# Clock-keeping filler matmuls added to the tensor-engine stages of the linear-attention block

A Trainium2 kernel in raw Bass, reviewed for correctness before it was run.

## The reference

~~~python
import numpy as np
import jax
import jax.numpy as jnp
def _softmax(x, axis=-1):
    return jax.nn.softmax(x, axis=axis)
def _gelu(x):
    return jax.nn.gelu(x, approximate=True)
def _silu(x):
    return jax.nn.silu(x)
def _sigmoid(x):
    return jax.nn.sigmoid(x)
def _layernorm(x, axis=-1, eps=1e-05):
    m = jnp.mean(x, axis=axis, keepdims=True)
    v = jnp.var(x, axis=axis, keepdims=True)
    return (x - m) / jnp.sqrt(v + eps)
def _scatter_add(tgt, idx, src, axis=0):
    return tgt.at[idx].add(src)
def _segment_sum(src, seg, n):
    return jax.ops.segment_sum(src, seg, n)
kernel_name = 'mk_macaron_d2_jaxref_r8_a1fea6'
def setup_inputs(seed: int=0):
    np.random.seed(seed)
    _w = jnp.asarray
    def _L0_attn_setup():
        import jax, jax.numpy as jnp
        import numpy as np
        H = 8
        LN_EPS = 1e-05
        key = jax.random.key(seed)
        ks = jax.random.split(key, 4)
        B, S, D = (4, 256, 128)
        x = jax.random.normal(ks[0], (B, S, D), dtype=jnp.float32)
        sc = 1.0 / np.sqrt(D)
        Wq = jax.random.normal(ks[1], (D, D), dtype=jnp.float32) * sc
        Wk = jax.random.normal(ks[2], (D, D), dtype=jnp.float32) * sc
        Wv = jax.random.normal(ks[3], (D, D * H), dtype=jnp.float32) * sc
        return {'x': x, 'Wq': Wq, 'bq': jnp.zeros((D,), jnp.float32), 'Wk': Wk, 'bk': jnp.zeros((D,), jnp.float32), 'Wv': Wv, 'bv': jnp.zeros((D * H,), jnp.float32), 'gamma': jnp.ones((D,), jnp.float32), 'beta': jnp.zeros((D,), jnp.float32)}
    _L0_attn_in = _L0_attn_setup()
    def _L0_ffn_setup():
        import jax, jax.numpy as jnp
        import numpy as np
        DIM = 128
        def _reference_tuple_inner(x, W_r, W_k, W_v, mu_r, mu_k):
            B, T, C = x.shape
            x_prev = jnp.concatenate([jnp.zeros((B, 1, C), x.dtype), x[:, :-1, :]], axis=1)
            xr = mu_r * x + (1.0 - mu_r) * x_prev
            xk = mu_k * x + (1.0 - mu_k) * x_prev
            r = jax.nn.sigmoid(jnp.einsum('btc,dc->btd', xr, W_r))
            k = jnp.einsum('btc,dc->btd', xk, W_k)
            k_act = jnp.square(jax.nn.relu(k))
            out = r * jnp.einsum('btc,dc->btd', k_act, W_v)
            new_state = x[:, -1, :]
            return (out, new_state)
        key = jax.random.key(seed)
        ks = jax.random.split(key, 6)
        B, T, C = (8, 256, DIM)
        x = jax.random.normal(ks[0], (B, T, C), dtype=jnp.float32)
        s = 1.0 / np.sqrt(C)
        W_r = jax.random.uniform(ks[1], (C, C), jnp.float32, -s, s)
        W_k = jax.random.uniform(ks[2], (C, C), jnp.float32, -s, s)
        W_v = jax.random.uniform(ks[3], (C, C), jnp.float32, -s, s)
        mu_r = jax.random.uniform(ks[4], (C,), jnp.float32)
        mu_k = jax.random.uniform(ks[5], (C,), jnp.float32)
        return {'x': x, 'W_r': W_r, 'W_k': W_k, 'W_v': W_v, 'mu_r': mu_r, 'mu_k': mu_k}
    _L0_ffn_in = _L0_ffn_setup()
    def _L1_attn_setup():
        import jax, jax.numpy as jnp
        import numpy as np
        NUM_HEADS = 8
        BETA_MIN, BETA_MAX = (0.85, 0.999)
        ROPE_BASE = 10000.0
        def _rope_cache(L, d):
            half = d // 2
            inv_freq = 1.0 / ROPE_BASE ** (jnp.arange(half, dtype=jnp.float32) / half)
            freqs = jnp.arange(L, dtype=jnp.float32)[:, None] * inv_freq[None, :]
            return (jnp.cos(freqs), jnp.sin(freqs))
        def _apply_rope(x, cos, sin):
            B, H, L, D = x.shape
            xp = x.reshape(B, H, L, D // 2, 2)
            x1, x2 = (xp[..., 0], xp[..., 1])
            c = cos[None, None]
            s = sin[None, None]
            r1 = x1 * c - x2 * s
            r2 = x2 * c + x1 * s
            return jnp.stack([r1, r2], axis=-1).reshape(B, H, L, D)
        def _delta_scan(q, k, v, alpha, beta):
            B, H, L, Dh = q.shape
            qm = q.transpose(2, 0, 1, 3)
            km = k.transpose(2, 0, 1, 3)
            vm = v.transpose(2, 0, 1, 3)
            am = alpha.transpose(2, 0, 1)
            bm = beta.transpose(2, 0, 1)
            def step(state, inp):
                qt, kt, vt, at, bt = inp
                state = state * bt[..., None, None] + at[..., None, None] * (kt[..., :, None] * vt[..., None, :])
                ot = jnp.einsum('bhd,bhde->bhe', qt, state)
                return (state, ot)
            state0 = jnp.zeros((B, H, Dh, Dh), dtype=q.dtype)
            _, outs = jax.lax.scan(step, state0, (qm, km, vm, am, bm))
            return outs.transpose(1, 2, 0, 3)
        key = jax.random.key(seed)
        B, L, D, H = (2, 256, 128, NUM_HEADS)
        ks = jax.random.split(key, 8)
        scale = np.sqrt(6.0 / (D + D)).astype(np.float32)
        Wq = jax.random.uniform(ks[0], (D, D), jnp.float32, -scale, scale)
        Wk = jax.random.uniform(ks[1], (D, D), jnp.float32, -scale, scale)
        Wv = jax.random.uniform(ks[2], (D, D), jnp.float32, -scale, scale)
        Wo = jax.random.uniform(ks[3], (D, D), jnp.float32, -scale, scale)
        bo = jnp.zeros((D,), jnp.float32)
        Wbeta = jax.random.normal(ks[4], (H, D), jnp.float32) * 0.02
        bbeta = jnp.full((H,), float(np.log(0.97 / 0.03)), jnp.float32)
        Walpha = jax.random.normal(ks[5], (H, D), jnp.float32) * 0.02
        balpha = jnp.zeros((H,), jnp.float32)
        x = jax.random.normal(ks[6], (B, L, D), jnp.float32)
        return {'x': x, 'Wq': Wq, 'Wk': Wk, 'Wv': Wv, 'Wbeta': Wbeta, 'bbeta': bbeta, 'Walpha': Walpha, 'balpha': balpha, 'Wo': Wo, 'bo': bo}
    _L1_attn_in = _L1_attn_setup()
    def _L1_ffn_setup():
        import jax, jax.numpy as jnp
        import numpy as np
        IN_DIM = 128
        HIDDEN = 128
        OUT_DIM = 128
        NUM_EXPERTS = 16
        TOP_K = 2
        ROUTER_TEMP = 1.0
        LN_EPS = 1e-05
        def _layernorm(h, g, b):
            mu = jnp.mean(h, axis=-1, keepdims=True)
            var = jnp.mean(jnp.square(h - mu), axis=-1, keepdims=True)
            return (h - mu) * jax.lax.rsqrt(var + LN_EPS) * g + b
        key = jax.random.key(seed)
        ks = jax.random.split(key, 8)
        s_in = 1.0 / np.sqrt(IN_DIM)
        s_h = 1.0 / np.sqrt(HIDDEN)
        x = jax.random.normal(ks[0], (4, 256, IN_DIM), dtype=jnp.float32)
        Wr = jax.random.uniform(ks[1], (IN_DIM, NUM_EXPERTS), jnp.float32, -s_in, s_in)
        br = jax.random.uniform(ks[2], (NUM_EXPERTS,), jnp.float32, -s_in, s_in)
        W1 = jax.random.uniform(ks[3], (NUM_EXPERTS, IN_DIM, HIDDEN), jnp.float32, -s_in, s_in)
        b1 = jax.random.uniform(ks[4], (NUM_EXPERTS, HIDDEN), jnp.float32, -s_in, s_in)
        g1 = jnp.ones((NUM_EXPERTS, HIDDEN), jnp.float32)
        be1 = jnp.zeros((NUM_EXPERTS, HIDDEN), jnp.float32)
        W2 = jax.random.uniform(ks[5], (NUM_EXPERTS, HIDDEN, OUT_DIM), jnp.float32, -s_h, s_h)
        b2 = jax.random.uniform(ks[6], (NUM_EXPERTS, OUT_DIM), jnp.float32, -s_h, s_h)
        return {'x': x, 'Wr': Wr, 'br': br, 'W1': W1, 'b1': b1, 'g1': g1, 'be1': be1, 'W2': W2, 'b2': b2}
    _L1_ffn_in = _L1_ffn_setup()
    _d = {'L0_attn_x': _L0_attn_in['x'], 'L0_attn_Wq': _L0_attn_in['Wq'], 'L0_attn_bq': _L0_attn_in['bq'], 'L0_attn_Wk': _L0_attn_in['Wk'], 'L0_attn_bk': _L0_attn_in['bk'], 'L0_attn_Wv': _L0_attn_in['Wv'], 'L0_attn_bv': _L0_attn_in['bv'], 'L0_attn_gamma': _L0_attn_in['gamma'], 'L0_attn_beta': _L0_attn_in['beta'], 'L0_ffn_W_r': _L0_ffn_in['W_r'], 'L0_ffn_W_k': _L0_ffn_in['W_k'], 'L0_ffn_W_v': _L0_ffn_in['W_v'], 'L0_ffn_mu_r': _L0_ffn_in['mu_r'], 'L0_ffn_mu_k': _L0_ffn_in['mu_k'], 'L1_attn_Wq': _L1_attn_in['Wq'], 'L1_attn_Wk': _L1_attn_in['Wk'], 'L1_attn_Wv': _L1_attn_in['Wv'], 'L1_attn_Wbeta': _L1_attn_in['Wbeta'], 'L1_attn_bbeta': _L1_attn_in['bbeta'], 'L1_attn_Walpha': _L1_attn_in['Walpha'], 'L1_attn_balpha': _L1_attn_in['balpha'], 'L1_attn_Wo': _L1_attn_in['Wo'], 'L1_attn_bo': _L1_attn_in['bo'], 'L1_ffn_Wr': _L1_ffn_in['Wr'], 'L1_ffn_br': _L1_ffn_in['br'], 'L1_ffn_W1': _L1_ffn_in['W1'], 'L1_ffn_b1': _L1_ffn_in['b1'], 'L1_ffn_g1': _L1_ffn_in['g1'], 'L1_ffn_be1': _L1_ffn_in['be1'], 'L1_ffn_W2': _L1_ffn_in['W2'], 'L1_ffn_b2': _L1_ffn_in['b2']}
    _x0 = _d['L0_attn_x']
    _d['L0_attn_x'] = jax.random.normal(jax.random.fold_in(jax.random.key(seed), 1), (2, 1024, 128), dtype=_x0.dtype)
    del _x0
    return _d
def reference(L0_attn_x, L0_attn_Wq, L0_attn_bq, L0_attn_Wk, L0_attn_bk, L0_attn_Wv, L0_attn_bv, L0_attn_gamma, L0_attn_beta, L0_ffn_W_r, L0_ffn_W_k, L0_ffn_W_v, L0_ffn_mu_r, L0_ffn_mu_k, L1_attn_Wq, L1_attn_Wk, L1_attn_Wv, L1_attn_Wbeta, L1_attn_bbeta, L1_attn_Walpha, L1_attn_balpha, L1_attn_Wo, L1_attn_bo, L1_ffn_Wr, L1_ffn_br, L1_ffn_W1, L1_ffn_b1, L1_ffn_g1, L1_ffn_be1, L1_ffn_W2, L1_ffn_b2):
    def _L0_attn_ref(x, Wq, bq, Wk, bk, Wv, bv, gamma, beta):
        import jax, jax.numpy as jnp
        import numpy as np
        H = 8
        LN_EPS = 1e-05
        B, S, D = x.shape
        dk = D // H
        mu = jnp.mean(x, axis=-1, keepdims=True)
        var = jnp.mean(jnp.square(x - mu), axis=-1, keepdims=True)
        xn = (x - mu) * jax.lax.rsqrt(var + LN_EPS) * gamma + beta
        q = (xn @ Wq + bq).reshape(B, S, H, dk).transpose(0, 2, 1, 3)
        k = (xn @ Wk + bk).reshape(B, S, H, dk).transpose(0, 2, 1, 3)
        v = (xn @ Wv + bv).reshape(B, S, H, D).transpose(0, 2, 1, 3)
        scores = jnp.einsum('bhsd,bhtd->bhst', q, k) / jnp.sqrt(jnp.asarray(dk, x.dtype))
        p = jax.nn.softmax(scores, axis=-1)
        att = jnp.einsum('bhst,bhtd->bhsd', p, v)
        out = att.reshape(S, B, D, H).sum(axis=-1).reshape(B, S, D)
        return out
    def _L0_ffn_ref(x, W_r, W_k, W_v, mu_r, mu_k):
        import jax, jax.numpy as jnp
        import numpy as np
        DIM = 128
        def _reference_tuple_inner(x, W_r, W_k, W_v, mu_r, mu_k):
            B, T, C = x.shape
            x_prev = jnp.concatenate([jnp.zeros((B, 1, C), x.dtype), x[:, :-1, :]], axis=1)
            xr = mu_r * x + (1.0 - mu_r) * x_prev
            xk = mu_k * x + (1.0 - mu_k) * x_prev
            r = jax.nn.sigmoid(jnp.einsum('btc,dc->btd', xr, W_r))
            k = jnp.einsum('btc,dc->btd', xk, W_k)
            k_act = jnp.square(jax.nn.relu(k))
            out = r * jnp.einsum('btc,dc->btd', k_act, W_v)
            new_state = x[:, -1, :]
            return (out, new_state)
        return _reference_tuple_inner(x, W_r, W_k, W_v, mu_r, mu_k)[0]
    def _L1_attn_ref(x, Wq, Wk, Wv, Wbeta, bbeta, Walpha, balpha, Wo, bo):
        import jax, jax.numpy as jnp
        import numpy as np
        NUM_HEADS = 8
        BETA_MIN, BETA_MAX = (0.85, 0.999)
        ROPE_BASE = 10000.0
        def _rope_cache(L, d):
            half = d // 2
            inv_freq = 1.0 / ROPE_BASE ** (jnp.arange(half, dtype=jnp.float32) / half)
            freqs = jnp.arange(L, dtype=jnp.float32)[:, None] * inv_freq[None, :]
            return (jnp.cos(freqs), jnp.sin(freqs))
        def _apply_rope(x, cos, sin):
            B, H, L, D = x.shape
            xp = x.reshape(B, H, L, D // 2, 2)
            x1, x2 = (xp[..., 0], xp[..., 1])
            c = cos[None, None]
            s = sin[None, None]
            r1 = x1 * c - x2 * s
            r2 = x2 * c + x1 * s
            return jnp.stack([r1, r2], axis=-1).reshape(B, H, L, D)
        def _delta_scan(q, k, v, alpha, beta):
            B, H, L, Dh = q.shape
            qm = q.transpose(2, 0, 1, 3)
            km = k.transpose(2, 0, 1, 3)
            vm = v.transpose(2, 0, 1, 3)
            am = alpha.transpose(2, 0, 1)
            bm = beta.transpose(2, 0, 1)
            def step(state, inp):
                qt, kt, vt, at, bt = inp
                state = state * bt[..., None, None] + at[..., None, None] * (kt[..., :, None] * vt[..., None, :])
                ot = jnp.einsum('bhd,bhde->bhe', qt, state)
                return (state, ot)
            state0 = jnp.zeros((B, H, Dh, Dh), dtype=q.dtype)
            _, outs = jax.lax.scan(step, state0, (qm, km, vm, am, bm))
            return outs.transpose(1, 2, 0, 3)
        B, L, D = x.shape
        H = NUM_HEADS
        Dh = D // H
        split = lambda y: y.reshape(B, L, H, Dh).transpose(0, 2, 1, 3)
        q = split(x @ Wq.T)
        k = split(x @ Wk.T)
        v = split(x @ Wv.T)
        cos, sin = _rope_cache(L, Dh)
        q = _apply_rope(q, cos, sin)
        k = _apply_rope(k, cos, sin)
        beta = BETA_MIN + (BETA_MAX - BETA_MIN) * jax.nn.sigmoid(x @ Wbeta.T + bbeta)
        alpha = jax.nn.sigmoid(x @ Walpha.T + balpha)
        beta = beta.transpose(0, 2, 1)
        alpha = alpha.transpose(0, 2, 1)
        out = _delta_scan(q, k, v, alpha, beta)
        out = out.transpose(0, 2, 1, 3).reshape(B, L, D)
        return out @ Wo.T + bo
    def _L1_ffn_ref(x, Wr, br, W1, b1, g1, be1, W2, b2):
        import jax, jax.numpy as jnp
        import numpy as np
        IN_DIM = 128
        HIDDEN = 128
        OUT_DIM = 128
        NUM_EXPERTS = 16
        TOP_K = 2
        ROUTER_TEMP = 1.0
        LN_EPS = 1e-05
        def _layernorm(h, g, b):
            mu = jnp.mean(h, axis=-1, keepdims=True)
            var = jnp.mean(jnp.square(h - mu), axis=-1, keepdims=True)
            return (h - mu) * jax.lax.rsqrt(var + LN_EPS) * g + b
        orig_shape = x.shape[:-1]
        x_flat = x.reshape(-1, x.shape[-1])
        logits = (x_flat @ Wr + br) / max(ROUTER_TEMP, 1e-06)
        probs = jax.nn.softmax(logits, axis=-1)
        topk_w, topk_idx = jax.lax.top_k(probs, TOP_K)
        topk_w = topk_w / jnp.clip(jnp.sum(topk_w, axis=-1, keepdims=True), 1e-09)
        h = jnp.einsum('nc,ech->neh', x_flat, W1) + b1
        h = _layernorm(h, g1, be1)
        h = jax.nn.gelu(h, approximate=False)
        expert_out = jnp.einsum('neh,eho->neo', h, W2) + b2
        sel = jnp.take_along_axis(expert_out, topk_idx[:, :, None], axis=1)
        y_flat = jnp.sum(sel * topk_w[:, :, None], axis=1)
        return y_flat.reshape(*orig_shape, y_flat.shape[-1])
    x = L0_attn_x
    x = x + 0.5 * _L0_ffn_ref(_layernorm(x, axis=-1), L0_ffn_W_r, L0_ffn_W_k, L0_ffn_W_v, L0_ffn_mu_r, L0_ffn_mu_k)
    x = x + _L0_attn_ref(_layernorm(x, axis=-1), L0_attn_Wq, L0_attn_bq, L0_attn_Wk, L0_attn_bk, L0_attn_Wv, L0_attn_bv, L0_attn_gamma, L0_attn_beta)
    x = x + 0.5 * _L0_ffn_ref(_layernorm(x, axis=-1), L0_ffn_W_r, L0_ffn_W_k, L0_ffn_W_v, L0_ffn_mu_r, L0_ffn_mu_k)
    x = x + 0.5 * _L1_ffn_ref(_layernorm(x, axis=-1), L1_ffn_Wr, L1_ffn_br, L1_ffn_W1, L1_ffn_b1, L1_ffn_g1, L1_ffn_be1, L1_ffn_W2, L1_ffn_b2)
    x = x + _L1_attn_ref(_layernorm(x, axis=-1), L1_attn_Wq, L1_attn_Wk, L1_attn_Wv, L1_attn_Wbeta, L1_attn_bbeta, L1_attn_Walpha, L1_attn_balpha, L1_attn_Wo, L1_attn_bo)
    x = x + 0.5 * _L1_ffn_ref(_layernorm(x, axis=-1), L1_ffn_Wr, L1_ffn_br, L1_ffn_W1, L1_ffn_b1, L1_ffn_g1, L1_ffn_be1, L1_ffn_W2, L1_ffn_b2)
    return x
_drawn_inputs = setup_inputs
def setup_inputs(seed=0):
    import zlib
    import numpy as np
    out = dict(_drawn_inputs(seed))
    spreads = {'L0_attn_bq': (0.0, 0.1),
     'L0_attn_bk': (0.0, 2.0),
     'L0_attn_bv': (0.0, 0.1),
     'L0_attn_gamma': (1.0, 0.2),
     'L0_attn_beta': (0.0, 0.1),
     'L1_attn_bbeta': (3.4760987758636475, 0.2),
     'L1_attn_balpha': (0.0, 0.1),
     'L1_attn_bo': (0.0, 2.0),
     'L1_ffn_g1': (1.0, 0.2),
     'L1_ffn_be1': (0.0, 0.432)}
    factors = {'L0_ffn_mu_r': 3.151, 'L1_ffn_b1': 3.164}
    for name, (base, spread) in spreads.items():
        noise = np.random.default_rng([zlib.crc32(name.encode()), seed]).standard_normal(out[name].shape)
        drawn = base * np.exp(spread * noise) if base else spread * noise
        out[name] = jnp.asarray(drawn.astype(out[name].dtype))
    for name, factor in factors.items():
        out[name] = (out[name] * factor).astype(out[name].dtype)
    return out
~~~

## The kernel before

This version passed the check below.

Parts that the change does not touch are left out, as marked.

~~~python
from contextlib import ExitStack
import concourse.bass as bass
from concourse import mybir
F32 = mybir.dt.float32
BF16 = mybir.dt.bfloat16
I32 = mybir.dt.int32
ACT = mybir.ActivationFunctionType
ALU = mybir.AluOpType
AX = mybir.AxisListType
P = 128
B, S = 2, 1024
NT = B * S // P
TB = NT // B
NH, DK = 8, 16
NE = 16
EPS = 1e-5
BETA_MIN, BETA_MAX = 0.85, 0.999
RSQRT_SEED = float(0x5F3759DF)
CLOCK_FILL = 28
PAD = 8
WCOLS = {}
_at = 0
# ... lines 23 to 27 left out
WTOTAL = _at
CCOLS = {}
# ... lines 30 to 33 left out
CTOTAL = _at
RCOLS = {}
# ... lines 36 to 39 left out
RTOTAL = _at
def build(nc, A):
    with ExitStack() as ctx:
        def sb(name, shape, dt=F32):
            return ctx.enter_context(nc.sbuf_tensor(name, shape, dt))
        def sem(name):
            return ctx.enter_context(nc.semaphore(name))
# ... lines 47 to 75 left out
        ps = ctx.enter_context(nc.psum_tensor("ps", [P, 8, 512], F32))
        scratch = nc.dram_tensor("att_parts", [B, 2, NH, 3, DK, S], BF16, kind="Internal").ap()
        n_rows = (2 * S // P + NE - 1) * P
        bias_parts = nc.dram_tensor("bias_parts", [NE, 3, P], BF16, kind="Internal").ap()
        b1_rows = nc.dram_tensor("b1_rows", [NE, P], F32, kind="Internal").ap()
        rows_in = [nc.dram_tensor(f"rows_in{b}", [n_rows, P], F32, kind="Internal").ap() for b in range(B)]
        rows_out = [nc.dram_tensor(f"rows_out{b}", [n_rows, P], F32, kind="Internal").ap() for b in range(B)]
# ... lines 83 to 158 left out
        class Chain:
            def __init__(self, steps):
                self.steps, self.last = steps, 0
        def keep_clock(pe, bank, n):
            for _ in range(n):
                pe.matmul(ps[:, bank, :], zerob[:, 0:P], zerob[:, :], start=True, stop=True)
# ... lines 165 to 180 left out
        def rsqrt(vs, out, v, n, at=12, ti=0):
# ... lines 182 to 185 left out
            for it in range(3):
                yield vs.mark(nc.vector.tensor_tensor(t, y, y, ALU.mult))
                yield vs.mark(nc.vector.tensor_tensor(t, t, hv, ALU.mult))
                yield vs.mark(nc.vector.scalar_tensor_tensor(out=out if it == 2 else y, in0=t, scalar=1.5, in1=y,
                                                       op0=ALU.add, op1=ALU.mult))
        STATS_DONE, VARIANCE_DONE, ROOT_DONE = 20, 7, 8
# ... lines 192 to 196 left out
        def norm_vector_stats(dve, vs, n, half, double, apply=True):
# ... lines 198 to 205 left out
            d, d2, v, v2 = (small[:, i, 0:TB] for i in (4, 5, 6, 7))
            scale, eps = (1.0 + EPS, EPS * EPS / (1.0 + EPS)) if double else (1.0, EPS)
            nc.vector.tensor_tensor(d, me, mo, ALU.subtract)
            nc.vector.scalar_tensor_tensor(out=v2, in0=ve, scalar=P * eps, in1=vo, op0=ALU.add, op1=ALU.add)
# ... lines 210 to 214 left out
            if (n, half) in ROOTS:
# ... lines 216 to 218 left out
                dve.wait_ge(Norm.root, ROOTS.index((n, half)) + 1)
            else:
                yield vs.mark(made)
                yield from rsqrt(vs, r, v, TB)
# ... lines 223 to 238 left out
        def norm_tensor(pe, n, half, groups=(0, 1)):
            pe.wait_ge(n.xl_v, n.applied[half] + 1)
            pe.wait_ge(n.xl_a, n.applied[half] + 1)
            for g in groups:
                if n.turned[half]:
                    pe.wait_ge(n.xt_a if g == 0 else n.xt_v, n.turned[half])
                for j in range(4):
                    ins = pe.transpose(ps[:, n.banks[half][g], j * P:(j + 1) * P], xl[:, TB * half + 4 * g + j, :], cc("ident"))
# ... lines 247 to 264 left out
        def norm_xt_in(n, half, g, permuted):
            turned = ps[:, n.banks[half][g], :]
            return turned.rearrange("c (r j) -> c j r", j=8) if permuted else turned
        def norm_scalar_xt(act, n, half, permuted=False, affine=False):
            act.wait_ge(n.tp, 2 * n.turned[half] + 1)
            if affine:
                ins = nc.scalar.activation(xt_out(half, 0, permuted), norm_xt_in(n, half, 0, permuted), ACT.Identity,
                                           bias=wc("beta"), scale=wc("gamma"))
            else:
                ins = nc.scalar.activation(xt_out(half, 0, permuted), norm_xt_in(n, half, 0, permuted), ACT.Copy)
            ins.then_inc(n.xt_a, 1)
# ... lines 276 to 278 left out
        def norm_vector_xt(dve, n, half, permuted=False, affine=False):
            dve.wait_ge(n.tp, 2 * n.turned[half] + 2)
            if affine:
                ins = nc.vector.tensor_scalar(xt_out(half, 1, permuted), norm_xt_in(n, half, 1, permuted), wc("gamma"),
                                              wc("beta"), ALU.mult, ALU.add)
            else:
                ins = nc.vector.tensor_copy(xt_out(half, 1, permuted), norm_xt_in(n, half, 1, permuted))
            ins.then_inc(n.xt_v, 1)
# ... lines 287 to 371 left out
        NQ = 4
# ... lines 373 to 410 left out
        HEADS = [(b, h) for b in range(B) for h in range(NH)]
        NO = 2 * len(HEADS) // NQ
# ... lines 413 to 415 left out
        STACKED = {1: 4 + 1, 2: 8, 4: 8 + 1, 6: 8}
        PAIRS = (4, 6)
        TURN_AFTER = 2
        BY_PRODUCT = 2
        ROW_BANKS, VALUE_BANK = (0, 1, 3, 3), 3
        RING_FIRST = 18
        RING_SECOND, SECOND_OVER = 37, 26
        RING_OVER = 212
        IN_RING = 6
# ... lines 425 to 444 left out
        NSC = 32 * NO
        FREE_FROM = 216
        def ring_upto(n):
            return paced(n, len(ring))
        def score_bank(n):
            return n % 3 if n < FREE_FROM else (0, 1, 2, 5)[(n - FREE_FROM) % 4]
        def att_tensor_project(pe, n, half):
            pe.wait_ge(n.xt_a, n.turned[half] + 1)
# ... lines 453 to 456 left out
        V_BANKS = (6, 2)
        def att_tensor_qk(pe, half, i, groups=(0, 1)):
# ... lines 459 to 463 left out
            for g in groups:
                ins = pe.matmul(ps[:, (0 if half else 2 * i) + g, :], wc(("att_q", "att_k")[i]),
                                xt[:, half, PAD + 512 * g:PAD + 512 * (g + 1)], start=True, stop=True)
            if 1 in groups:
# ... lines 468 to 477 left out
        Q_PARTS, K_PARTS = (0, 0, 1, 2, 0, 1), (1, 2, 0, 0, 0, 1)
        NSEL = 3 * NQ
        SELECT_BANKS = (2, 3)
# ... lines 481 to 485 left out
        def att_tensor_select(pe, i):
# ... lines 487 to 489 left out
            if i < 2:
                pe.wait_ge(a.r1, 2)
                pe.wait_ge(a.p3, i + 1)
            else:
                pe.wait_ge(a.sel, i - 1)
            for c in range(3):
                one, two = parts[2 * c], parts[2 * c + 1]
                out = ps[32 * c:32 * c + 32, SELECT_BANKS[i % 2], :]
                if one == two:
                    ins = pe.matmul(out, a_sel[:, h, 16:48], a_parts[:, first + one, at:at + 512], start=True, stop=True)
                else:
                    pe.matmul(out, a_sel[:, h, 32:64], a_parts[:, first + one, at:at + 512], start=True, stop=False)
                    ins = pe.matmul(out, a_sel[:, h, 0:32], a_parts[:, first + two, at:at + 512], start=False, stop=True)
# ... lines 503 to 508 left out
        def att_bias(i):
            return wc("bq" if i == 0 else "bk")
        def att_scalar_part1(act, i):
            act.wait_ge(a.raw, i + 1)
# ... lines 513 to 519 left out
        def att_scalar_part2(act, half, i):
            u = 2 * half + i
            act.wait_ge(a.r1, u + 1)
            nc.scalar.activation(part_of(half, 3 * i + 1), a_f1[i] if half else a_r[i], ACT.Copy).then_inc(a.p2, 1)
        def att_vector_rest(dve, half, i):
            u = 2 * half + i
            dve.wait_ge(a.p1, u + 1)
            if half:
                nc.vector.tensor_tensor(a_f1[i], a_f1[i], part_of(1, 3 * i), ALU.subtract).then_inc(a.r1, 1)
            else:
                nc.vector.scalar_tensor_tensor(out=two_banks(a_r[i]), in0=ps[:, 2 * i:2 * i + 2, :], scalar=att_bias(i),
                                               in1=two_banks(part_of(0, 3 * i)), op0=ALU.add, op1=ALU.subtract)\
                    .then_inc(a.r1, 1)
        def att_vector_part3(dve, half, i):
            u = 2 * half + i
            dve.wait_ge(a.r1, u + 1)
            dve.wait_ge(a.p2, u + 1)
            nc.vector.tensor_tensor(part_of(half, 3 * i + 2), a_f1[i] if half else a_r[i], part_of(half, 3 * i + 1),
                                    ALU.subtract).then_inc(a.p3, 1)
        def att_vector_values(dve, half):
# ... lines 540 to 592 left out
        LAST_TURNS = {NO - 2: 4, NO - 1: VALUE_BANK}
        def att_tensor(pe, between, ahead, summed):
            class done:
                ring = 0
            def ring_units(upto):
                while done.ring < upto:
# ... lines 599 to 623 left out
                    elif kind == "row":
# ... lines 625 to 630 left out
                        ins.then_inc(a.mp, 1)
                    else:
                        pe.wait_ge(a.ot_a, o + 1)
                        pe.wait_ge(a.mpu, u - 1)
# ... lines 635 to 641 left out
            def scores(n):
# ... lines 643 to 654 left out
                elif n >= 3:
                    pe.wait_ge(a.ex, n - 2 if n < FREE_FROM + 3 else n - 3)
                pe.matmul(ps[:, score_bank(n), :], a_ks[0:99, b, h0 + h4, i * P:(i + 1) * P],
                          a_qs[0:99, b, h0 + h4, half * 512:(half + 1) * 512], start=True, stop=True).then_inc(a.st, 1)
# ... lines 659 to 668 left out
            def turn_out(o):
                if o == NO - 1:
                    pe.wait_ge(a.ot_v, 1)
                else:
                    pe.wait_ge(a.ot_a, o + 1)
                turned_out(o, LAST_TURNS[o]).then_inc(a.otp, 1)
# ... lines 675 to 693 left out
        def att_vector(dve, vs, between, in_last_octet, copied):
            class done:
                ring = 0
            def ring_units(upto):
                while done.ring < upto:
# ... lines 699 to 714 left out
                    elif kind == "row":
                        dve.wait_ge(a.mp, u + 1)
                        nc.vector.tensor_copy(a_qs[96:99, 0, 2 * k:2 * k + 2, 512:1024], ps[96:99, bank:bank + 2, :]).then_inc(a.mpu, 1)
                    else:
                        dve.wait_ge(a.mp, u + 1)
                        out_scaled(o, bank).then_inc(a.mpu, 1)
# ... lines 721 to 790 left out
        NTL = 2 * S // P + NE - 1
        NGR = (NTL + 3) // 4
        LEAD = 3
# ... lines 794 to 825 left out
        TURN_IN_BANKS = (0, 1)
        HIDDEN_BANKS = (2, 3, 4, 5)
        TURN_BANK, OUT_BANK = 6, 7
        FILL_BANK = 2
# ... lines 830 to 949 left out
        SLOT_DONE = 9
# ... lines 951 to 1021 left out
        def moe_tensor(pe, pair, between):
# ... lines 1023 to 1081 left out
            turn_in(u0)
            keep_clock(pe, HIDDEN_BANKS[3], 2)
            hidden(u0)
            turn_in(u0 + 1)
# ... lines 1086 to 1090 left out
            between(1)
            keep_clock(pe, HIDDEN_BANKS[3], 6)
            pe.wait_ge(pair[1].slot, pair[1].i + 1)
            for u in range(u0, last - LEAD):
# ... lines 1095 to 1107 left out
        def turn_bank(left):
            return TURN_IN_BANKS[0] if left == 2 else TURN_BANK
        def out_bank(left):
            return TURN_IN_BANKS[1] if left == 2 else OUT_BANK
        def moe_scalar(act, pair, between):
            u0 = NGR * pair[0].i
# ... lines 1114 to 1160 left out
        def moe_vector_tiles(dve, vs, pair, slots, behind):
# ... lines 1162 to 1171 left out
                at, pos = place(first)
                k = 4 * (last - first) + tiles_in(last)
                st = t_ss[:, at, pos:pos + k, :]
                v, d = small[:, 19, 0:k], small[:, 15, 0:k]
                nc.vector.scalar_tensor_tensor(out=v, in0=st[:, :, 2], scalar=P * EPS, in1=st[:, :, 5], op0=ALU.add, op1=ALU.add)
                yield vs.mark(nc.vector.tensor_tensor(d, st[:, :, 1], st[:, :, 4], ALU.subtract))
                yield vs.mark(nc.vector.scalar_tensor_tensor(out=d, in0=d, scalar=0.25, in1=d, op0=ALU.mult, op1=ALU.mult))
                yield vs.mark(nc.vector.scalar_tensor_tensor(out=v, in0=v, scalar=1.0 / P, in1=d, op0=ALU.mult, op1=ALU.add))
                yield from rsqrt(vs, t_rs[:, at, pos:pos + k], v, k, at=16, ti=1)
            def scaled(u):
                k = tiles_in(u)
                at, pos = place(u)
                if u >= u0 + 4:
                    dve.wait_ge(t.zt, u - 3)
                nc.vector.tensor_tensor(
                    t_z[:, u % 4, 0:k, :], ps[:, HIDDEN_BANKS[u % 4], 0:P * k].rearrange("p (j f) -> p j f", f=P),
                    bc(t_rs[:, at, pos:pos + k].unsqueeze(2), [P, k, P]), ALU.mult).then_inc(t.z, 1)
            last = u0 + 2 * NGR - 1
            for u in range(u0 - 1, last + 1, 2):
                groups = range(max(u, u0), min(u + 1, last) + 1)
                for v in groups:
                    summed(v)
                dve.wait_ge(t.ss, groups[-1] + 1)
                if u < u0:
                    vs.finish_both(slots, Chain(rstds(groups[0], groups[-1])))
                else:
                    vs.finish(Chain(rstds(groups[0], groups[-1])))
                for v in groups:
                    scaled(v)
            behind()
        def moe_vector_add(dve, vs, m):
            b = m.b
            dve.wait_ge(m.gate, m.i + 1)
            for q in range(4):
                dve.wait_ge(t.yg[q], 64 * (m.i + 1))
                for j in (2 * q, 2 * q + 1):
                    xq = x[:, TB * b + j, :]
                    ins = nc.vector.scalar_tensor_tensor(out=xq, in0=t_yg[:, b, 0, j, :], scalar=r_e[b][:, 0, j:j + 1], in1=xq,
                                                         op0=ALU.mult, op1=ALU.add)
                vs.step(ins)
                for j in (2 * q, 2 * q + 1):
                    xq = x[:, TB * b + j, :]
                    ins = nc.vector.scalar_tensor_tensor(out=xq, in0=t_yg[:, b, 1, j, :], scalar=r_e[b][:, 1, j:j + 1], in1=xq,
                                                         op0=ALU.mult, op1=ALU.add)
                ins.then_inc(m.added, 1)
            dve.wait_ge(m.added, 4 * (m.i + 1))
        NG = 2 * NH
        l_qm = [arena_f(0, 4, S), arena_f(8192, 4, S)]
        l_k = [arena_f(4096, TB, P), arena_f(24576, TB, P)]
        l_kt = [arena_f(5120, S), arena_f(25600, S)]
        l_qt = [arena_f(6144, S), arena_f(26624, S)]
        l_te = [arena_f(7168, TB, P), arena_f(12288, TB, P)]
        l_ot = [arena_f(14336, TB, P), arena_f(13312, TB, P)]
        l_dqt = [arena_f(4096, S), arena_f(24576, S)]
        l_vp = arena_f(20480, NT, NH, 2 * DK)
        l_as = [arena_f(17408, NH, P), arena_f(18432, NH, P)]
        l_gate = [route_f(0, TB, NG), arena_f(27648, TB, NG)]
        l_ln = [route_f(128, TB, NH), arena_f(27776, TB, NH)]
        l_dk = [route_f(192, TB, NH), arena_f(27840, TB, NH)]
        l_tot = [route_f(256, TB, NH), arena_f(27904, TB, NH)]
        l_dq = [route_f(320, TB, NH), arena_f(27968, TB, NH)]
        l_r2 = small[:, 23, 0:NT]
        l_et = small[:, 22, 0:NT]
        l_rope = arena_f(28032, 2, 2 * S)
        l_s = xl
        l_wp = [wvs, bvs]
        FRONT = {"turn": 0, "ab": 2, "k": 3, "cum": 7, "q": 8, "kt": 12, "v": 14, "kv": 16, "dqt": 18}
        FRONT_BANKS = [(4, 5, 6, 7), (6, 7)]
        class l:
            tables = sem("l_rope_tables")
            sums, centred, swapped = sem("l_weight_sums"), sem("l_weights_centred"), sem("l_weights_swapped")
            tp, xt = sem("l_x_turned"), sem("l_x_in")
            ab, ab_in, gate = sem("l_gate_products"), sem("l_gates_scaled"), sem("l_gates")
            sig, bet, ln = sem("l_sigmoids"), sem("l_beta"), sem("l_ln_beta")
            cum, dec, dqs, dqr = sem("l_sums"), sem("l_decays"), sem("l_query_decay"), sem("l_query_decay_spread")
            kp, kr, kd = sem("l_k_products"), sem("l_k_times_table"), sem("l_k_roped")
            qp, qr, qd, qm = sem("l_q_products"), sem("l_q_times_table"), sem("l_q_roped"), sem("l_q_by_head")
            kt, ktc = sem("l_k_turned"), sem("l_k_in")
            vps, vp, clear = sem("l_v_products"), sem("l_values_spread"), sem("l_values_cleared")
            dqt, dqtc = sem("l_query_decay_turned"), sem("l_query_decay_in")
            kv, te, s = sem("l_kv"), sem("l_kv_in"), sem("l_states")
            sc, as_ = sem("l_scores"), sem("l_scores_masked")
            o, oc = sem("l_out"), sem("l_out_in")
            done, y = sem("l_projected"), sem("l_x_added")
        def front_bank(b, kind, i):
            banks = FRONT_BANKS[b]
            return banks[(FRONT[kind] + i) % len(banks)]
        def front_in(b, step):
            kind = max((k for k in FRONT if FRONT[k] <= step), key=lambda k: FRONT[k])
            i = step - FRONT[kind]
            return {"turn": (l.xt, 2 * b + i + 1), "ab": (l.ab_in, b + 1), "k": (l.kr, 4 * b + i + 1), "cum": (l.dec, 3 * b + 3),
                    "q": (l.qr, 4 * b + i + 1), "kt": (l.ktc, 2 * b + i + 1), "v": (l.vp, 4 * b + 2 * i + 2),
                    "kv": (l.te, 2 * b + i + 1), "dqt": (l.dqtc, 2 * b + i + 1)}[kind]
        def columns(b, t):
            return xt[:, b, PAD + t * P:PAD + (t + 1) * P]
        def lin_weight(name):
            a0 = WCOLS["lin_qkvab"][0]
            at, n = {"q": (0, P), "k": (P, P), "v": (2 * P, P), "ab": (3 * P, NG)}[name]
            return w[:, a0 + at:a0 + at + n]
        SUMS_BANK = 5
        def lin_tensor_sums(pe):
            a0, r0 = WCOLS["lin_qkvab"][0], WCOLS["router"][0]
            pe.matmul(ps[:, SUMS_BANK, 0:3 * P + NG], cc("ones"), w[:, a0:a0 + 3 * P + NG], start=True, stop=True)
            pe.matmul(ps[:, SUMS_BANK, 400:400 + NE], cc("ones"), w[:, r0:r0 + NE], start=True, stop=True).then_inc(l.sums, 1)
        def lin_vector_centre(dve):
            dve.wait_ge(l.sums, 1)
            for at, n, a0 in ((0, 3 * P + NG, WCOLS["lin_qkvab"][0]), (400, NE, WCOLS["router"][0])):
                nc.vector.scalar_tensor_tensor(out=w[:, a0:a0 + n], in0=ps[:, SUMS_BANK, at:at + n], scalar=-1.0 / P, in1=w[:, a0:a0 + n],
                                               op0=ALU.mult, op1=ALU.add).then_inc(l.centred, 1)
        def lin_pool_swap(pool):
            pool.wait_ge(l.centred, 2)
            for name, dst in zip(("q", "k"), l_wp):
                src = lin_weight(name).rearrange("p (i two) -> p i two", two=2)
                out = dst[:, :].rearrange("p (i two) -> p i two", two=2)
                for k in range(2):
                    nc.gpsimd.tensor_copy(out[:, :, k], src[:, :, 1 - k]).then_inc(l.swapped, 1)
            pool.wait_ge(l.swapped, 4)
        class LinTensor:
            def __init__(self, pe, b, m):
                self.pe, self.b, self.m = pe, b, m
            def bank(self, kind, i):
                step = FRONT[kind] + i
                n = len(FRONT_BANKS[self.b])
                if step >= n:
                    self.pe.wait_ge(*front_in(self.b, step - n))
                elif self.b:
                    self.pe.wait_ge(l.dqtc, step + 1)
                return front_bank(self.b, kind, i)
            def turn(self, g):
                bank = self.bank("turn", g)
                self.pe.wait_ge(self.m.added, 4 * self.m.i + 2 * g + 2)
                for j in range(4):
                    ins = self.pe.transpose(ps[:, bank, j * P:(j + 1) * P], x[:, TB * self.b + 4 * g + j, :], cc("ident"))
                ins.then_inc(l.tp, 1)
            def ab(self):
                bank = self.bank("ab", 0)
                self.pe.wait_ge(l.xt, 2 * self.b + 2)
                for t in range(TB):
                    ins = self.pe.matmul(ps[:, bank, t * NG:(t + 1) * NG], columns(self.b, t), lin_weight("ab"), start=True, stop=True)
                ins.then_inc(l.ab, 1)
            def k(self, i):
                bank = self.bank("k", i)
                self.pe.wait_ge(l.swapped, 4)
                for j in range(2):
                    for k, wk in enumerate((lin_weight("k"), l_wp[1][:, :])):
                        ins = self.pe.matmul(ps[:, bank, 256 * j + P * k:256 * j + P * k + P], columns(self.b, 2 * i + j), wk,
                                             start=True, stop=True)
                ins.then_inc(l.kp, 1)
            def cum(self):
                bank = self.bank("cum", 0)
                self.pe.wait_ge(l.ln, self.b + 1)
                ln = l_ln[self.b].rearrange("p t h -> p (t h)")
                self.pe.matmul(ps[:, bank, 0:64], cc("causal"), ln, start=True, stop=True)
                self.pe.matmul(ps[:, bank, 64:128], cc("ones"), ln, start=True, stop=True).then_inc(l.cum, 1)
            def q(self, i):
                bank = self.bank("q", i)
                g = i // 2
                self.pe.matmul(ps[:, bank, :], l_wp[0][:, :] if i % 2 else lin_weight("q"),
                               xt[:, self.b, PAD + 512 * g:PAD + 512 * (g + 1)], start=True, stop=True).then_inc(l.qp, 1)
            def k_turn(self, g):
                bank = self.bank("kt", g)
                self.pe.wait_ge(l.kd, 4 * self.b + 2 * g + 2)
                for j in range(4):
                    ins = self.pe.transpose(ps[:, bank, j * P:(j + 1) * P], l_k[self.b][:, 4 * g + j, :], cc("ident"))
                ins.then_inc(l.kt, 1)
            def v(self, g):
                bank = self.bank("v", g)
                for j in range(4):
                    ins = self.pe.matmul(ps[:, bank, j * P:(j + 1) * P], columns(self.b, 4 * g + j), lin_weight("v"),
                                         start=True, stop=True)
                ins.then_inc(l.vps, 1)
            def kv(self, g):
                bank = self.bank("kv", g)
                self.pe.wait_ge(l.vp, 4 * self.b + 2 * g + 2)
                for j in range(4):
                    t = 4 * g + j
                    v = l_vp[:, TB * self.b + t, :, :].rearrange("p (i two) (a d) -> p i (two a) d", two=2, a=2)[:, :, 0::3, :]
                    ins = self.pe.matmul(ps[:, bank, j * P:(j + 1) * P], l_k[self.b][:, t, :], v, start=True, stop=True)
                ins.then_inc(l.kv, 1)
            def decay_turn(self, g):
                bank = self.bank("dqt", g)
                self.pe.wait_ge(l.dqr, self.b + 1)
                for j in range(4):
                    ins = self.pe.transpose(ps[:, bank, j * P:(j + 1) * P], l_ot[self.b][:, 4 * g + j, :], cc("ident"))
                ins.then_inc(l.dqt, 1)
            def scores(self, t):
                T = TB * self.b + t
                if T >= 2:
                    self.pe.wait_ge(l.as_, T - 1)
                if t % 4 == 0:
                    self.pe.wait_ge(l.ktc, T // 4 + 1)
                    self.pe.wait_ge(l.qm, T + 4)
                for k in range(2):
                    r = slice(64 * k, 64 * k + 64)
                    ins = self.pe.matmul(ps[:, 2 * (t % 2) + k, :], l_kt[self.b][r, t * P:(t + 1) * P],
                                         l_qm[self.b][r, :, t * P:(t + 1) * P], start=True, stop=True)
                    ins.then_inc(l.sc, 1)
            def values(self, t):
                T = TB * self.b + t
                g, at = T // 4, (t % 4) * P
                if t % 4 == 0 and g >= 2:
                    self.pe.wait_ge(l.y, g - 1)
                if t == 0:
                    self.pe.wait_ge(l.s, self.b + 1)
                self.pe.matmul(ps[:, 4 + g % 2, at:at + P], l_s[:, T, :], l_qt[self.b][:, t * P:(t + 1) * P], start=True, stop=False)
                self.pe.wait_ge(l.as_, T + 1)
                for par in range(2):
                    for i in range(4):
                        ins = self.pe.matmul(ps[32 * i:32 * i + 32, 4 + g % 2, at:at + P], l_vp[:, T, 2 * i + par, :],
                                             l_as[T % 2][:, 2 * i + par, :], start=False, stop=(par == 1))
                ins.then_inc(l.o, 1)
            def project(self, half):
                g = 2 * self.b + half
                self.pe.wait_ge(l.oc, g + 1)
                self.pe.wait_ge(s_set, 10)
                self.pe.matmul(ps[:, 4 + g % 2, :], onesb[0:96, :], bc(bo3[:, :].unsqueeze(1), [96, 4, P]), start=True, stop=False)
                for j in range(4):
                    ins = self.pe.matmul(ps[:, 4 + g % 2, j * P:(j + 1) * P], l_ot[self.b][:, 4 * half + j, :], wc("lin_o"),
                                         start=False, stop=(j == 3))
                ins.then_inc(l.done, 1)
        def lin_tensor(pe, m, routing, last):
            l0, l1 = LinTensor(pe, 0, m[0]), LinTensor(pe, 1, m[1])
            l0.turn(0)
            l0.turn(1)
            l0.ab()
            for i in range(4):
                l0.k(i)
            l0.cum()
            for i in range(4):
                l0.q(i)
            l0.k_turn(0)
            l0.k_turn(1)
            l0.v(0)
            l0.v(1)
            l0.kv(0)
            l0.kv(1)
            l0.decay_turn(0)
            l0.decay_turn(1)
            l0.scores(0)
            l0.scores(1)
            l0.values(0)
            l0.scores(2)
            l0.values(1)
            l1.turn(0)
            l1.turn(1)
            l1.ab()
            l0.scores(3)
            l0.values(2)
            l1.k(0)
            l1.k(1)
            l0.scores(4)
            l0.values(3)
            l1.k(2)
            l1.k(3)
            l0.scores(5)
            l0.values(4)
            l1.cum()
            l1.q(0)
            l1.q(1)
            l0.scores(6)
            l0.values(5)
            l0.project(0)
            l1.q(2)
            l1.q(3)
            l0.scores(7)
            l0.values(6)
            l1.k_turn(0)
            l1.k_turn(1)
            l0.values(7)
            l1.v(0)
            l1.v(1)
            l0.project(1)
            l1.kv(0)
            l1.kv(1)
            l1.decay_turn(0)
            l1.decay_turn(1)
            for t in range(TB):
                l1.scores(t)
                routing(2 * t - 1)
                if t:
                    l1.values(t - 1)
                if t == 6:
                    l1.project(0)
                routing(2 * t)
            l1.values(TB - 1)
            last(0)
            l1.project(1)
            last(1)
        class LinScalar:
            def __init__(self, act, b):
                self.act, self.b = act, b
            def x_in(self, g):
                self.act.wait_ge(l.tp, 2 * self.b + g + 1)
                nc.scalar.activation(xt[:, self.b, PAD + 512 * g:PAD + 512 * (g + 1)], ps[:, front_bank(self.b, "turn", g), :],
                                     ACT.Copy).then_inc(l.xt, 1)
            def gates(self):
                self.act.wait_ge(l.gate, self.b + 1)
                nc.scalar.activation(l_gate[self.b], l_gate[self.b], ACT.Sigmoid).then_inc(l.sig, 1)
                self.act.wait_ge(l.bet, self.b + 1)
                nc.scalar.activation(l_ln[self.b], l_ln[self.b], ACT.Ln).then_inc(l.ln, 1)
            def decays(self):
                bank = front_bank(self.b, "cum", 0)
                cum, tot = (ps[:, bank, 64 * i:64 * i + 64].rearrange("p (t h) -> p t h", h=NH) for i in range(2))
                self.act.wait_ge(l.cum, self.b + 1)
                nc.scalar.activation(l_dq[self.b], cum, ACT.Exp).then_inc(l.dec, 1)
                nc.scalar.activation(l_dk[self.b], cum, ACT.Exp, scale=-1.0).then_inc(l.dec, 1)
                nc.scalar.activation(l_tot[self.b], tot, ACT.Exp).then_inc(l.dec, 1)
            def decay_spread(self):
                self.act.wait_ge(l.dqs, self.b + 1)
                nc.scalar.activation(l_ot[self.b].rearrange("p t (h d) -> p t h d", h=NH),
                                     bc(l_dq[self.b].unsqueeze(3), [P, TB, NH, DK]), ACT.Copy).then_inc(l.dqr, 1)
            def q_in(self, g):
                self.act.wait_ge(l.qd, 2 * self.b + g + 1)
                for i in range(4):
                    nc.scalar.activation(l_qm[self.b][:, i, 512 * g:512 * (g + 1)], l_qt[self.b][:, 512 * g:512 * (g + 1)], ACT.Copy,
                                         scale=cc("quarter")[:, i:i + 1]).then_inc(l.qm, 1)
            def k_in(self, g):
                self.act.wait_ge(l.kt, 2 * self.b + g + 1)
                nc.scalar.activation(l_kt[self.b][:, 512 * g:512 * (g + 1)], ps[:, front_bank(self.b, "kt", g), :], ACT.Copy)\
                    .then_inc(l.ktc, 1)
            def decay_in(self, g):
                self.act.wait_ge(l.dqt, 2 * self.b + g + 1)
                nc.scalar.activation(l_dqt[self.b][:, 512 * g:512 * (g + 1)], ps[:, front_bank(self.b, "dqt", g), :], ACT.Copy)\
                    .then_inc(l.dqtc, 1)
        def lin_scalar(act):
            for b in range(B):
                half = LinScalar(act, b)
                half.x_in(0)
                half.x_in(1)
                half.gates()
                half.decays()
                half.q_in(0)
                half.q_in(1)
                half.k_in(0)
# ... lines 1506 to 1509 left out
        class LinVector:
# ... lines 1511 to 1570 left out
            def states(self):
# ... lines 1572 to 1585 left out
                for t in range(TB - 1):
                    T = TB * b + t
# ... lines 1588 to 1592 left out
            def mask(self, t):
                T = TB * self.b + t
# ... lines 1595 to 1694 left out
        ROOTS = [(n0, 0), (n0, 1), (n1, 0), (n1, 1), (n2, 0), (n3, 0), (n2, 1), (n4, 0), (n4, 1), (n5, 0), (n5, 1)]
# ... lines 1696 to 1837 left out
        HALVES = ((0, 1), (2, 3))
# ... lines 1839 to 2030 left out
        def _(pe):
            pe.wait_ge(s_set, 2)
            keep_clock(pe, 0, CLOCK_FILL)
            pe.wait_ge(s_w, 48)
            pe.wait_ge(s_set, 4)
            norm_tensor(pe, n0, 0)
            lin_tensor_sums(pe)
            keep_clock(pe, 0, 3)
            ffn_tensor_k(pe, f0, 0)
            ffn_tensor_r(pe, f0, 0)
# ... lines 2041 to 2056 left out
            att_tensor(pe, tensor_in_attention, tensor_in_first_octet, lambda pe: moe_tensor_count(pe, m3[0]))
            keep_clock(pe, FILL_BANK, 24)
            norm_tensor(pe, n2, 1)
            keep_clock(pe, FILL_BANK, 6)
            ffn_tensor_k(pe, f2, 1)
            for q in range(2):
# ... lines 2063 to 2066 left out
            raw_tensor(pe, 1, 1, lambda g: pe.wait_ge(f2.added, 2 * B + g + 3), (0,))
            keep_clock(pe, FILL_BANK, 1)
            raw_tensor(pe, 1, 1, lambda g: pe.wait_ge(f2.added, 2 * B + g + 3), (1,))
            moe_tensor_logits(pe, m3[1])
            moe_tensor_scales(pe, m3[0])
            keep_clock(pe, FILL_BANK, 10)
            moe_tensor_count(pe, m3[1])
            keep_clock(pe, FILL_BANK, 9)
            def between_m3(k):
                if k == 0:
                    moe_tensor_turn_bases(pe, m3[1])
                else:
                    moe_tensor_scales(pe, m3[1])
            moe_tensor(pe, m3, between_m3)
# ... lines 2081 to 2095 left out
            def routed_before(g):
                pe.wait_ge(l.y, 3 + g)
                pe.wait_ge(m5[0].pick if g else m5[0].gsel, m5[0].i + 1)
            def behind_last_chunk(g):
                if g:
                    moe_tensor_logits(pe, m5[1], (0,))
                raw_tensor(pe, 3, 1, routed_before, (g,))
                if g:
                    moe_tensor_logits(pe, m5[1], (1,))
                else:
                    keep_clock(pe, 0, 2)
            lin_tensor(pe, m3, routing_m5, behind_last_chunk)
            keep_clock(pe, FILL_BANK, 18)
            moe_tensor_count(pe, m5[1])
            keep_clock(pe, FILL_BANK, 9)
            def between_m5(k):
                if k == 0:
                    moe_tensor_turn_bases(pe, m5[1])
                else:
                    moe_tensor_scales(pe, m5[1])
            moe_tensor(pe, m5, between_m5)
def shape_constants(np):
# ... lines 2118 to 2130 left out
    table = np.tile(table, (1, 1, NH))
# ... lines 2132 to 2141 left out
def kernel(**inputs):
# ... lines 2143 to 2160 left out
    A = {k: nc.dram_tensor(f"in_{k}", v.shape, F32, kind="ExternalInput").ap() for k, v in arrays.items()}
    A["out"] = nc.dram_tensor("out_x", (B * S, P), F32, kind="ExternalOutput").ap()
# ... lines 2163 to 2166 left out
~~~

## The change

The tensor engine idles at several waits inside the linear attention, long enough for its clock to drop back to half rate. The change issues short runs of zero matmuls (`keep_clock`) ahead of those waits: in `turn`, `ab`, `k_turn`, `kv` and the first `values`. Each run goes into the PSUM bank that the stage is about to overwrite, so it needs no extra bank and no extra semaphore.

~~~diff
--- before.py
+++ after.py
@@ -1298,14 +1298,17 @@
                     self.pe.wait_ge(l.dqtc, step + 1)
                 return front_bank(self.b, kind, i)
             def turn(self, g):
                 bank = self.bank("turn", g)
+                if self.b:
+                    keep_clock(self.pe, bank, 5 if g else 3)
                 self.pe.wait_ge(self.m.added, 4 * self.m.i + 2 * g + 2)
                 for j in range(4):
                     ins = self.pe.transpose(ps[:, bank, j * P:(j + 1) * P], x[:, TB * self.b + 4 * g + j, :], cc("ident"))
                 ins.then_inc(l.tp, 1)
             def ab(self):
                 bank = self.bank("ab", 0)
+                keep_clock(self.pe, bank, 2)
                 self.pe.wait_ge(l.xt, 2 * self.b + 2)
                 for t in range(TB):
                     ins = self.pe.matmul(ps[:, bank, t * NG:(t + 1) * NG], columns(self.b, t), lin_weight("ab"), start=True, stop=True)
                 ins.then_inc(l.ab, 1)
@@ -1329,8 +1332,10 @@
                 self.pe.matmul(ps[:, bank, :], l_wp[0][:, :] if i % 2 else lin_weight("q"),
                                xt[:, self.b, PAD + 512 * g:PAD + 512 * (g + 1)], start=True, stop=True).then_inc(l.qp, 1)
             def k_turn(self, g):
                 bank = self.bank("kt", g)
+                if g == 0:
+                    keep_clock(self.pe, bank, 2 if self.b else 8)
                 self.pe.wait_ge(l.kd, 4 * self.b + 2 * g + 2)
                 for j in range(4):
                     ins = self.pe.transpose(ps[:, bank, j * P:(j + 1) * P], l_k[self.b][:, 4 * g + j, :], cc("ident"))
                 ins.then_inc(l.kt, 1)
@@ -1341,8 +1346,10 @@
                                          start=True, stop=True)
                 ins.then_inc(l.vps, 1)
             def kv(self, g):
                 bank = self.bank("kv", g)
+                if self.b:
+                    keep_clock(self.pe, bank, 8 if g else 6)
                 self.pe.wait_ge(l.vp, 4 * self.b + 2 * g + 2)
                 for j in range(4):
                     t = 4 * g + j
                     v = l_vp[:, TB * self.b + t, :, :].rearrange("p (i two) (a d) -> p i (two a) d", two=2, a=2)[:, :, 0::3, :]
@@ -1371,8 +1378,10 @@
                 g, at = T // 4, (t % 4) * P
                 if t % 4 == 0 and g >= 2:
                     self.pe.wait_ge(l.y, g - 1)
                 if t == 0:
+                    if g == 0:
+                        keep_clock(self.pe, 4, 5)
                     self.pe.wait_ge(l.s, self.b + 1)
                 self.pe.matmul(ps[:, 4 + g % 2, at:at + P], l_s[:, T, :], l_qt[self.b][:, t * P:(t + 1) * P], start=True, stop=False)
                 self.pe.wait_ge(l.as_, T + 1)
                 for par in range(2):
~~~

## The check

The check is the build for the chip, then a run in the instruction-level simulator with its race detector on. The run must end, and the outputs must be finite and agree with the reference within bounds. The ways it can end:

A. it passes
B. a data race: two accesses to the same memory (SBUF, PSUM or DRAM) that nothing orders, a PSUM bank conflict among them
C. a semaphore race: a wait that different increments can meet, or an increment or clear that is not ordered with a wait and can change what the wait sees
D. deadlock or hang: instructions wait on each other for ever, whether the build finds the cycle, the simulator stops, or the run times out
E. NaN or inf turns up in an output or on the way
F. wrong values: finite, but they differ from the reference by more than the check allows
G. a read of memory that was never written or still holds another tile's data, or an access out of bounds
H. the build refuses the kernel: no space, an operand or instruction that the hardware rules do not allow, or a check of the builder such as low-precision accumulation
I. the chip stops the program with an error

## The review, before the run

`keep_clock(pe, bank, n)` writes all 128 partitions and all 512 columns of a bank with zeros, and it waits for nothing. Each filler is therefore safe only if the bank's last reader was waited for earlier in PE program order. The wait printed after a filler no longer protects its bank.

**`turn`, b=1.** Steps 0 and 1 of `FRONT_BANKS[1]` are banks 6 and 7. `bank()` first waits `l.dqtc` ≥ 1 and ≥ 2. These are the ScalarE copies of `dqt` steps 18 and 19, which were the last users of banks 6 and 7 for b=0. Safe.

**`ab`.**
- b=1 is step 2, bank 6. It waits `front_in(1, 0)`, which is `l.xt` ≥ 3, the copy out of `turn(0)`. Safe.
- b=0 is step 2 of four banks, so `bank()` waits for nothing and the filler hits bank 6 (`TURN_BANK` of the expert stage). The last expert group's turned data there must reach SBUF before PE can run that group's output matmul. PE has also passed `m.added` in both `l0.turn` calls. The expert lines are left out, but this looks closed.

**`k_turn(0)`.** b=0 is step 12, bank 4, after `l.qr` ≥ 1, so q(0) has been consumed. b=1 is bank 6 after `l.qr` ≥ 7, so q(2) has been consumed. Safe.

**`kv`, b=1.** Step 16 waits `front_in(1, 14)`, which is `l.vp` ≥ 6. Step 17 waits `l.vp` ≥ 8. The wait after each filler is the same one, so these fillers cover no idle time, but they are ordered.

**`values`, first call.** `keep_clock(self.pe, 4, 5)` uses a literal bank and stands before `self.pe.wait_ge(l.s, self.b + 1)`. For b=0, bank 4 serves steps 0, 4, 8, 12 and 16. Step 16 is `kv(0)`, whose reader is signalled by `l.te` ≥ 1 according to `front_in`.

PE would wait on that `l.te` only at a step 20, and the front ends at step 19. These are all the PE waits between `kv(0)`'s matmuls and the new filler:
- `kv(1)`: `l.ktc` ≥ 2 and `l.vp` ≥ 4.
- `decay_turn(0)` and `decay_turn(1)`: `l.vp` ≥ 2 and ≥ 4, and `l.dqr` ≥ 1.
- `scores(0)`: `l.ktc` ≥ 1 and `l.qm` ≥ 4.
- `scores(1)`: nothing.

None of them names the read of `kv(0)`. Previously `l.s` ordered it, because the states are built from `l_te`; the first write of bank 4 came after that wait. The filler now comes before it, so PE may zero bank 4 while `kv(0)` is being copied out.

The Trainium skill's PSUM page says such an overlap of two engines on one bank and quadrant is not arbitrated: it raises a collision error and can corrupt the read. Even if simulated timing lets the copy finish first, no semaphore orders the two.

One rescue remains. `l.dqr` follows `l.dqs`, whose producer is left out. If VectorE issued it after the `kv(0)` copy, the order would exist indirectly. The query decay needs only `l.dec`, so an earlier place is more natural. The visible ScalarE methods contain no `l.te` increment, so the copy is most likely on VectorE.

**Other points.**
- Semaphore counts are unchanged; the fillers neither increment nor wait, so no new deadlock or semaphore race appears.
- `zerob` is still used by fillers before and after this block, so it is initialised and alive.
- Operand shapes match existing `keep_clock` calls.
- Every stage that follows a filler opens its own accumulation with `start=True` or transposes over the bank. Leftover zeros do not enter a result where the bank was free.

The place that deserves least trust is the bank-4 filler in `values`.

Chances: A 0.27, B 0.63, C 0.02, D 0.01, E 0.01, F 0.03, G 0.01, H 0.01, I 0.01.

Forecast: B

## The result

The version failed with a data race.

~~~text
PsumBankConflict: PSUM bank conflict (core 0): PE WRITE(ps) and the earlier DVE READ(ps) both use PSUM bank 4, partitions 0-31, and nothing orders them: the earlier instruction is DVE instruction #750 and engine PE is only synchronized with DVE instructions through #746. Two engines may not access one 2048-byte PSUM bank within the same 32-partition quadrant at the same time, reads included and whether or not their bytes overlap (here partitions 0-127 on DVE and 0-127 on PE): the bank is one single-ported RAM per partition and the hardware does not arbitrate. On trn2 the NEFF runs to completion and NRT reports TRAINIUM_NC_ERROR_TYPE_PSUM_COLLISION (NRT_EXEC_COMPLETED_WITH_ERR, code 1004), a colliding read can return corrupted data and a colliding Activation or DVE write is mostly dropped; measured for every pairing of a PE write, an Activation read or write and a DVE read or write in one block, clean across quadrants and across banks. Order the two with a semaphore wait, or put them on different banks. (neuron-cc's scheduler fences such pairs, in a pass concourse does not run; Tile serializes the accesses to each PSUM bank.)
Prior Instruction I-2202 : DVE TensorScalarPtr out=[dt.float32@arena_set+7552:[[32128, 128], [1, 128]]] in=[dt.float32@ps_set+2432:[[4096, 128], [1, 128]], dt.float32@small_set+1411:[[1536, 128], [1, 1]], dt.float32@cst_set+256:[[581, 128], [1, 128]]] op0=AluOpType.mult reverse0=False op1=AluOpType.mult reverse1=False apply_transpose=False is_tensor_scalar_addr=False is_scalar_tensor_tensor=True is_tensor_tensor_scan=False negate_second_output=False  update:S[l_kv_in]++1
Current Instruction I-7356 :  PE Matmult out=[dt.float32@ps_set+2048:[[4096, 128], [1, 512]]] in=[dt.bfloat16@zerob_set:[[512, 128], [1, 512]], dt.bfloat16@zerob_set:[[512, 128], [1, 128]]] start_tensor_calc=True stop_tensor_calc=True tile_size=(128, 128) tile_position=(0, 0) 
~~~

## The repair

A later version passed the same check. Against the failing version:

~~~diff
--- before.py
+++ after.py
@@ -1374,18 +1374,19 @@
                                          l_qm[self.b][r, :, t * P:(t + 1) * P], start=True, stop=True)
                     ins.then_inc(l.sc, 1)
             def values(self, t):
                 T = TB * self.b + t
                 g, at = T // 4, (t % 4) * P
                 if t % 4 == 0 and g >= 2:
                     self.pe.wait_ge(l.y, g - 1)
                 if t == 0:
                     if g == 0:
+                        self.pe.wait_ge(l.te, 1)
                         keep_clock(self.pe, 4, 5)
                     self.pe.wait_ge(l.s, self.b + 1)
                 self.pe.matmul(ps[:, 4 + g % 2, at:at + P], l_s[:, T, :], l_qt[self.b][:, t * P:(t + 1) * P], start=True, stop=False)
                 self.pe.wait_ge(l.as_, T + 1)
                 for par in range(2):
                     for i in range(4):
                         ins = self.pe.matmul(ps[32 * i:32 * i + 32, 4 + g % 2, at:at + P], l_vp[:, T, 2 * i + par, :],
                                              l_as[T % 2][:, 2 * i + par, :], start=False, stop=(par == 1))
                 ins.then_inc(l.o, 1)
~~~

## Why

**The lines at fault.** In `values`, the change put `keep_clock(self.pe, 4, 5)` in front of `self.pe.wait_ge(l.s, self.b + 1)`. Each filler is a `start=True` matmul into `ps[:, bank, :]`, so it writes all 512 columns on 128 partitions. `keep_clock` itself waits for nothing. The guards `t == 0` and `g == 0` make this a single site: `values(0)` for b=0. For b=1, T=8 gives g=2.

**Who still uses bank 4.** `FRONT_BANKS[0]` is (4, 5, 6, 7), and `kv(0)` is step 16, so `front_bank` returns bank 4. The next step that would reuse the bank, and so wait for its reader through `front_in`, is step 20. The front ends at step 19.

**PE waits after `kv(0)`'s matmuls, in code order:**
- `kv(1)`: `l.ktc` ≥ 2, then `l.vp` ≥ 4.
- `decay_turn(0)`: `l.vp` ≥ 2, then `l.dqr` ≥ 1.
- `decay_turn(1)`: `l.vp` ≥ 4, then `l.dqr` ≥ 1.
- `scores(0)`: `l.ktc` ≥ 1 and `l.qm` ≥ 4.
- `scores(1)`: nothing.

None of these names `l.te`, which `front_in` gives as the signal that a `kv` bank has been read. Before the change, the first write of bank 4 after `kv(0)` stood behind `l.s` ≥ 1. The change moved the first write ahead of that wait.

**The message in numbers.** The PE output starts at `ps_set+2048`, which is 4 · 512, and is 512 columns long: the whole of bank 4. The DVE input starts at `ps_set+2432`, which is 4 · 512 + 384: bank 4, columns 384 to 511, where `kv(0)` writes j = 3. Its output, `arena_set+7552`, is 7168 + 3 · 128, which is tile 3 of `l_te[0]`. It increments `l_kv_in`, the name of `l.te`.

The message says PE is synchronised with DVE only through #746, and this read is #750. Whatever order `l.dqr` and the other waits carry across therefore stops short of it.

**The repair.** It adds one line, `self.pe.wait_ge(l.te, 1)`, directly before the filler. The reported read is the instruction that carries an increment of `l.te`, and `front_in` counts one increment per `kv` group, so the first increment belongs to `kv(0)`. A wait for 1 orders that read before the filler. Reads of j = 0 to 2 issued earlier on VectorE precede it in that engine's in-order queue.

This is a real ordering and does not merely quiet the check. The later version passed with it as its only difference. The fillers may still run between that copy and the arrival of `l.s`.

The fillers in `turn`, `ab`, `k_turn` and `kv` are untouched by the repair, and that version passed with them, so they have nothing to do with this fault. The `k_turn(0)` filler for b=0 also hits bank 4, but it stands before `kv(0)` in PE order and behind `l.qr` ≥ 1.

**Not settled.** The VectorE code that reads `kv` is left out, so which instruction #746 is and which wait brought PE to it cannot be read off. No run shows whether the failing version's values would have been wrong, or how much time the fillers save.

## On a chip

It can do harm on a chip. The Trainium skill's PSUM page says that two engines on one bank and quadrant at once are not arbitrated, that the run ends with a collision error (status 1004), and that colliding reads mostly return wrong data. By the code, a filler that ran wholly before the copy would also hand `l_te` zeros; whether real timing overlaps or reorders the two is not run.

## The review in hindsight

The forecast was right, and so was the place. The deciding step was to treat a filler as a new first writer of its bank and to list every PE wait between `kv(0)`'s matmuls and the filler: "None of them names the read of `kv(0)`." Noticing that the front stops at step 19, so that the step-20 wait on `l.te` never occurs, explained why the usual bank protection was missing.

The review left one rescue open: an indirect order through `l.dqr`, if VectorE issued the query decay's producer after the copy. The message closes it, since PE's knowledge of VectorE ended at #746, before the read at #750. With the VectorE code left out, that could not be decided by reading.

The judgement that the copy was "most likely on VectorE" was confirmed by the message. The other fillers it called safe or closed stayed in the version that passed, including the one in `ab` for b=0 that rested on omitted lines.

## What to carry to other kernels

A dummy matmul that only keeps the clock up is still a write to its PSUM bank, here to the whole of it. When one is put in front of an existing wait, check whether that wait was what ordered the bank's last reader before the next writer. List the waits the engine has passed since the bank was last filled, and look for one that covers the last read by each engine that reads the bank. Where there is none, wait on that reader's own semaphore before the filler, as the repair does. Look hardest where a rotating bank scheme ends and a literal bank number takes over, because the rotation's reuse wait no longer fires there.
